# A change to a kernel

A Trainium2 kernel in raw Bass. Each change is traced through the code before it is run; then its result is given, and at the end why.

## The inputs

From the reference program:

~~~python
kernel_name = 'mk_xattn_ffn_d1_seqx_r8_78fb73'
~~~

The reference program's inputs, by name, type and shape:

~~~text
x: float32 [4, 256, 256]
itok_BxS_13_99985: int32 [4, 256]
ctx_2048: float32 [4, 256, 256]
L0_ffn_gate_w: float32 [1024, 256]
L0_ffn_gate_b: float32 [1024]
L0_ffn_val_w: float32 [1024, 256]
L0_ffn_val_b: float32 [1024]
L0_ffn_out_w: float32 [256, 1024]
L0_ffn_out_b: float32 [256]
~~~

## The kernel

This version passes the check below. Parts that the changes do not touch are left out, as marked.

~~~python
from contextlib import ExitStack
import numpy as np
import concourse.bass as bass
from concourse import mybir
ALU = mybir.AluOpType
ACT = mybir.ActivationFunctionType
AXIS_X = mybir.AxisListType.X
F32 = mybir.dt.float32
F32R = mybir.dt.float32r
BF16 = mybir.dt.bfloat16
I32 = mybir.dt.int32
P = 128
TOKENS, D = 1024, 256
E, F = 4, 256
HIDDEN = 4 * D
VOCAB = 12500
PER_EXPERT = VOCAB // E
TILES = TOKENS // P
GROUPS = 2
GT = TILES // GROUPS
GN = GT * P
KD = D // P
KH = HIDDEN // P
# ... lines 24 to 29 stand in the diff
CLIP = 1e-5
QMAX = 127.0
# ... lines 32 to 34 left out
def build(nc, x, ids, ctx_t, gate_t, val_t, out_t, gate_b, val_b, out_b, eye, out):
    with ExitStack() as stack:
        def sb(name, shape, dt):
            return stack.enter_context(nc.sbuf_tensor(name, shape, dt))
        def sem(name):
            return stack.enter_context(nc.semaphore(name))
        x_sb = sb("x_sb", [P, TILES, D], F32)
# ... lines 42 to 45 left out
        ctx_sb = sb("ctx_sb", [P, E, KD, F], F32)
        ctx_hi = sb("ctx_hi", [P, E, KD, F], F32R)
        ctx_lo = sb("ctx_lo", [P, E, KD, F], F32R)
        ge = sb("ge", [P, E - 1, TOKENS], BF16)
        mask = sb("mask", [P, E - 1, TOKENS], BF16)
        minus_half = sb("minus_half", [P, GT], F32)
        stats = sb("stats", [P, TILES, 6], F32)
        mean_var = sb("mean_var", [P, TILES, 2], F32)
        var_eps = sb("var_eps", [P, TILES], F32)
        rstd = sb("rstd", [P, TILES], F32)
        shift = sb("shift", [P, TILES], F32)
        shift2 = sb("shift2", [P, TILES], F32)
# ... lines 58 to 68 stand in the diff
        gamma = sb("gamma", [P, 3], F32)
        half = sb("half", [P, 3], F32)
        neg_half = sb("neg_half", [P, 3], F32)
# ... lines 72 to 82 stand in the diff
        x1b = sb("x1b", [P, TILES, D], F32)
        stats2 = sb("stats2", [P, TILES, 6], F32)
        mean_var2 = sb("mean_var2", [P, TILES, 2], F32)
        var_eps2 = sb("var_eps2", [P, TILES], F32)
# ... lines 87 to 95 left out
        qt = sb("qt", [P, TILES, KD + 1, P], BF16)
        gate_act = sb("gate_act", [P, 2, HIDDEN], F32)
        hid = sb("hid", [P, 2, HIDDEN], F32)
# ... lines 99 to 101 left out
        deq_out = sb("deq_out", [P, TILES], F32)
        hid_q = sb("hid_q", [P, 2, HIDDEN], BF16)
# ... lines 104 to 113 stand in the diff
        gamma_ps = [bank[7][:, i:i + 1] for i in range(3)]
        x_in = [sem(f"x_in{i}") for i in range(3)]
        ids_in = sem("ids_in")
        eye_in = sem("eye_in")
        ctx_in = [sem(f"ctx_in{e}") for e in range(E)]
        w_in = [sem(f"w_in{i}") for i in range(3)]
        bias_in = sem("bias_in")
# ... lines 121 to 126 left out
        shift_made = sem("shift_made")
        shift2_made = sem("shift2_made")
        deq_out_made = sem("deq_out_made")
        ln_chain = sem("ln_chain")
        var_ready = sem("var_ready")
        rstd_made = sem("rstd_made")
        h_made = sem("h_made")
        ht_done = sem("ht_done")
# ... lines 135 to 141 stand in the diff
        gu_made = sem("gu_made")
        gu_hi_made = sem("gu_hi_made")
        gu_lo_made = sem("gu_lo_made")
        y_done = sem("y_done")
        abs_summed = sem("abs_summed")
        w_total = sem("w_total")
        gamma_chain = sem("gamma_chain")
        gamma_made = sem("gamma_made")
        above_made = sem("above_made")
        w_q_made = sem("w_q_made")
        bias_chain = sem("bias_chain")
        bias_parts = sem("bias_parts")
        bias_placed = sem("bias_placed")
        x1_made = sem("x1_made")
        x1b_made = sem("x1b_made")
        var2_ready = sem("var2_ready")
# ... lines 158 to 172 left out
        hid_rounded = sem("hid_rounded")
        hid_q_made = sem("hid_q_made")
# ... lines 175 to 180 stand in the diff
        out_v = out.rearrange("(p j) d -> p j d", p=P)
        def in_group(g):
            return slice(g * GT, (g + 1) * GT)
        def flat(ap):
            return ap.rearrange("p a b -> p (a b)")
        block = stack.enter_context(nc.Block())
        @block.sync
        def _(sp):
            sp.dma_start(x_sb[:, 0:2, :], x_v[:, 0:2, :]).then_inc(x_in[0], 16)
            sp.dma_start(x_sb[:, 2:4, :], x_v[:, 2:4, :]).then_inc(x_in[1], 16)
# ... lines 191 to 212 stand in the diff
            sp.wait_ge(stored, 16 * TILES)
        @block.gpsimd
        def _(pool):
            pool.memset(minus_half[:, :], -0.5).then_inc(consts, 1)
            pool.memset(ones[:, :], 1.0).then_inc(consts, 1)
            pool.memset(bias_rows[:, :], 0.0).then_inc(consts, 1)
            def make_rstd(first, count, variance, result, ready, need, made):
                pool.wait_ge(ready, need)
# ... lines 221 to 231 stand in the diff
                pool.tensor_scalar(h2[:, j, :], h2[:, j, :], scale_x[:, j:j + 1], ROUND,
                                   ALU.mult, ALU.add).then_inc(h2_rounded, 1)
            def make_q(j):
                pool.wait_ge(h2_rounded, j + 1)
                pool.wait_ge(consts, 4)
                pool.tensor_scalar(q_ext[:, j, 0:D], h2[:, j, :], -ROUND, 1.0,
                                   ALU.add, ALU.mult).then_inc(q_made, 1)
            pool.wait_ge(consts, 1)
            make_rstd(0, 2, var_eps, rstd, var_ready, 1, rstd_made)
            make_rstd(2, 2, var_eps, rstd, var_ready, 2, rstd_made)
# ... lines 242 to 247 stand in the diff
                if e == 0:
                    pool.wait_ge(mask0_made, 1)
                elif e < E - 1:
# ... lines 251 to 270 stand in the diff
                pool.tensor_scalar(hid[:, j % 2, :], hid[:, j % 2, :], scale_h[:, j:j + 1], ROUND,
                                   ALU.mult, ALU.add).then_inc(hid_rounded, 1)
                pool.wait_ge(hid_rounded, j + 1)
                if j >= 2:
# ... lines 275 to 288 stand in the diff
            def split_ctx(e):
                act.wait_ge(ctx_in[e], 16)
                act.activation(ctx_hi[:, e, :, :], ctx_sb[:, e, :, :], ACT.Copy).then_inc(ctx_hi_made, 1)
            def split_ht(g, k):
                act.wait_ge(ht_done, KD * g + k + 1)
                act.activation(ht_hi[:, k, g * GN:(g + 1) * GN], ht_ps[k], ACT.Copy).then_inc(ht_hi_made, 1)
            def sum_weights(i, c):
                act.wait_ge(w_in[i], 16)
                if i + c:
                    act.wait_ge(abs_summed, 2 * i + c)
                act.activation(w_abs[:, :], w_sb[:, i, c * 1024:(c + 1) * 1024], ACT.Abs,
                               accum_out=w_sum[:, i, c:c + 1]).then_inc(abs_summed, 1)
            def norm(j, source, rs, sh, target, made):
                act.activation(target[:, j, :], source[:, j, :], ACT.Identity, scale=rs[:, j:j + 1],
                               bias=sh[:, j:j + 1]).then_inc(made, 1)
            def copy_qt(g, b):
                act.wait_ge(qt_done, 2 * g + b + 1)
                j = g * GT + 2 * b
                act.activation(qt[:, j:j + 2, :, :].rearrange("p j k t -> p (j k t)"),
                               flat(qt_ps[b]), ACT.Copy).then_inc(qt_made, 1)
            split_ctx(0)
            split_ctx(1)
            split_ht(0, 0)
            split_ht(0, 1)
# ... lines 313 to 350 stand in the diff
                        act.wait_ge(gv_done, CH * j + c + 1)
                        act.wait_ge(deq_made, j // GT + 1)
                        if j >= 2:
                            act.wait_ge(hid_made, CH * (j - 2) + c + 1)
                        act.activation(gate_act[:, j % 2, c * 512:(c + 1) * 512], gv_ps[2 * c], ACT.Silu,
                                       scale=deq[:, j, 0:1]).then_inc(gate_made, 1)
                    if c == 0 and j >= 2:
                        m = j - 2
                        act.wait_ge(hidt_done, m + 1)
# ... lines 360 to 368 stand in the diff
                        norm(t, x1, rstd2, shift2, h2, h2_made)
        @block.vector
        def _(dve):
            count = {"ln": 0}
# ... lines 373 to 379 stand in the diff
                before = count["ln"]
                for i, j in enumerate(tiles):
                    dve.wait_ge(ln_chain, before - len(tiles) + i + 1)
                    dve.bn_aggr(mv[:, j, :], st[:, j, :]).then_inc(ln_chain, 1)
                count["ln"] += len(tiles)
                dve.wait_ge(ln_chain, count["ln"])
                tiles = slice(tiles[0], tiles[-1] + 1)
                dve.tensor_scalar(ve[:, tiles], mv[:, tiles, 1], EPS, None, ALU.add).then_inc(ready, 1)
            def shift_of(g, mv, rs, sh, ready, need, made):
                dve.wait_ge(ready, need)
                tiles = in_group(g)
                dve.scalar_tensor_tensor(sh[:, tiles], mv[:, tiles, 0], -1.0, rs[:, tiles],
                                         ALU.mult, ALU.mult).then_inc(made, 1)
            def rest_ht(g, k):
                tokens = slice(g * GN, (g + 1) * GN)
                dve.wait_ge(ht_hi_made, KD * g + k + 1)
                dve.tensor_tensor(ht_lo[:, k, tokens], ht_ps[k], ht_hi[:, k, tokens].bitcast(F32),
                                  ALU.subtract).then_inc(ht_lo_made, 1)
# ... lines 398 to 404 stand in the diff
                                  ALU.is_ge).then_inc(ge_made, 1)
            def make_mask(e):
                dve.wait_ge(ge_made, e + 1)
                dve.tensor_tensor(mask[:, e, :], ge[:, e - 1, :], ge[:, e, :], ALU.subtract).then_inc(mask_made, 1)
            def make_gamma(i):
                dve.wait_ge(w_total, i + 1)
                dve.tensor_scalar(gamma[:, i:i + 1], gamma_ps[i], 1.0 / (HIDDEN * D), CLIP, ALU.mult,
                                  ALU.max).then_inc(gamma_chain, 1)
                dve.wait_ge(gamma_chain, i + 1)
                dve.tensor_scalar(half[:, i:i + 1], gamma[:, i:i + 1], 0.5, None, ALU.mult).then_inc(gamma_made, 1)
                dve.tensor_scalar(neg_half[:, i:i + 1], gamma[:, i:i + 1], -0.5, None, ALU.mult).then_inc(gamma_made, 1)
                dve.reciprocal(inv_gamma[:, i:i + 1], gamma[:, i:i + 1]).then_inc(gamma_made, 1)
            def find_above(i, c):
                dve.wait_ge(gamma_made, 3 * (i + 1))
                if i:
                    dve.wait_ge(w_q_made, 4 * i)
                part = slice(c * 1024, (c + 1) * 1024)
                dve.tensor_scalar(above[:, part], w_sb[:, i, part], half[:, i:i + 1], None,
                                  ALU.is_gt).then_inc(above_made, 1)
            def quantise(i, c):
                part = slice(c * 512, (c + 1) * 512)
                dve.wait_ge(above_made, 2 * i + c // 2 + 1)
                dve.scalar_tensor_tensor(w_q[:, i, part], w_sb[:, i, part], neg_half[:, i:i + 1], above[:, part],
# ... lines 428 to 451 stand in the diff
                dve.tensor_reduce(h2_max[:, tiles], h2[:, tiles, :], AXIS_X, ALU.max,
                                  apply_absolute_value=True).then_inc(scale_chain, 1)
            def scales_x(g):
                tiles = in_group(g)
                c = 7 * g + 2
                dve.wait_ge(scale_chain, c)
                dve.tensor_scalar(step_x[:, tiles], h2_max[:, tiles], CLIP, 1.0 / QMAX, ALU.max,
                                  ALU.mult).then_inc(scale_chain, 1)
                dve.wait_ge(scale_chain, c + 1)
                dve.reciprocal(scale_x[:, tiles], step_x[:, tiles]).then_inc(scale_x_made, 1)
                dve.wait_ge(consts, 4)
                dve.wait_ge(scale_x_made, g + 1)
                def spread(ap, n):
                    return ap[:, tiles].unsqueeze(2).to_broadcast([P, GT, n])
                dve.tensor_copy(q_ext[:, tiles, D:D + 3], spread(scale_x, 3)).then_inc(scale_chain, 1)
                dve.wait_ge(scale_chain, c + 2)
                dve.tensor_tensor(scale_r[:, tiles], scale_x[:, tiles], q_ext[:, tiles, D], ALU.subtract).then_inc(scale_chain, 1)
                dve.wait_ge(scale_chain, c + 3)
                dve.tensor_copy(q_ext[:, tiles, D + 3:D + 5], spread(scale_r, 2)).then_inc(scale_chain, 1)
                dve.wait_ge(scale_chain, c + 4)
                dve.tensor_tensor(scale_r2[:, tiles], scale_r[:, tiles], q_ext[:, tiles, D + 3], ALU.subtract).then_inc(scale_chain, 1)
                dve.wait_ge(scale_chain, c + 5)
                dve.tensor_copy(q_ext[:, tiles, D + 5], scale_r2[:, tiles]).then_inc(coef_made, 1)
                for i in range(2):
                    ins = dve.tensor_scalar(deq[:, tiles, i], step_x[:, tiles], gamma[:, i:i + 1], -1.0, ALU.mult, ALU.mult)
# ... lines 477 to 490 stand in the diff
                dve.wait_ge(x_in[i], 16)
                stats_of(tiles, x_sb, stats)
                variance_of(tiles, stats, mean_var, var_eps, var_ready)
            rest_ctx(0)
            for i, tiles in enumerate((first, second)):
                dve.wait_ge(rstd_made, i + 1)
                for j in tiles:
                    dve.tensor_scalar(h[:, j, :], x_sb[:, j, :], mean_var[:, j, 0:1], rstd[:, j:j + 1],
                                      ALU.subtract, ALU.mult).then_inc(h_made, 1)
# ... lines 500 to 575 stand in the diff
                dve.scalar_tensor_tensor(result[:, j, :], o_ps[j % 2], deq_out[:, j:j + 1], x1b[:, j, :],
                                         ALU.mult, ALU.add).then_inc(result_made, 1)
            for j in range(TILES):
                for c in range(CH):
                    dve.wait_ge(gate_made, CH * j + c + 1)
                    if j >= 2:
                        dve.wait_ge(hid_q_made, j - 1)
# ... lines 583 to 590 stand in the diff
                dve.wait_ge(hid_chain, 2 * j + 1)
                dve.tensor_scalar(step_h[:, j:j + 1], hid_max[:, j:j + 1], CLIP, 1.0 / QMAX, ALU.max,
                                  ALU.mult).then_inc(hid_chain, 1)
                dve.wait_ge(hid_chain, 2 * j + 2)
                dve.reciprocal(scale_h[:, j:j + 1], step_h[:, j:j + 1]).then_inc(scale_h_made, 1)
# ... lines 596 to 617 stand in the diff
                        if k == 0:
                            pe.wait_ge(h_made, g * GT + j + 1)
                        last = pe.transpose(ht_ps[k][:, j * P:(j + 1) * P],
                                            h[:, g * GT + j, k * P:(k + 1) * P], ident[:, :])
                    last.then_inc(ht_done, 1)
# ... lines 623 to 630 stand in the diff
                    for k in range(KD):
# ... lines 632 to 641 stand in the diff
                g, e, fb = unit(n)
                first, final = n % GU == 0, n % GU == GU - 1
# ... lines 644 to 658 stand in the diff
                for c in range(2):
                    last = pe.matmul(gamma_ps[i], ones[:, :], w_sum[:, i, c:c + 1], start=(c == 0), stop=(c == 1))
                last.then_inc(w_total, 1)
            def transpose_q(g, b):
                pe.wait_ge(q_made, g * GT + 2 * b + 2)
                pe.wait_ge(coef_made, g + 1)
                pe.wait_ge(ident_made, 1)
                pe.wait_ge(gamma_chain, 3)
                if g:
                    pe.wait_ge(qt_made, 2 * g)
                for j in range(2):
                    for k in range(KD + 1):
                        last = pe.transpose(qt_ps[b][:, j, k * P:(k + 1) * P],
                                            q_ext[:, g * GT + 2 * b + j, k * P:(k + 1) * P], ident_bf[:, :])
                last.then_inc(qt_done, 1)
# ... lines 674 to 685 stand in the diff
                for i in range(2):
                    for k in range(KD):
                        pe.matmul(gv_ps[2 * c + i], qt[:, j, k, :], gate_val[i][:, k, c * 512:(c + 1) * 512],
                                  start=(k == 0), stop=False)
                    last = pe.matmul(gv_ps[2 * c + i], qt[:, j, KD, :],
                                     bias_rows[:, i * HIDDEN + c * 512:i * HIDDEN + (c + 1) * 512],
                                     start=False, stop=True)
# ... lines 693 to 699 stand in the diff
                for k in range(KH):
                    last = pe.transpose(hidt_ps[j % 2][:, k, :], hid_q[:, j % 2, k * P:(k + 1) * P], ident_bf[:, :])
                last.then_inc(hidt_done, 1)
            def output(j):
                if j == 0:
# ... lines 705 to 736 stand in the diff
            for j in range(TILES):
                if j + 2 < TILES:
# ... lines 739 to 746 left out
def kernel(x, itok_BxS_13_99985, ctx_2048, L0_ffn_gate_w, L0_ffn_gate_b, L0_ffn_val_w, L0_ffn_val_b,
# ... lines 748 to 750 left out
    def lay(a):
        return np.ascontiguousarray(a)
    x, ids = np.asarray(x), np.asarray(itok_BxS_13_99985)
    ctx, gate, val, wo = (np.asarray(a) for a in (ctx_2048, L0_ffn_gate_w, L0_ffn_val_w, L0_ffn_out_w))
    arrays = {
        "x": lay(x.reshape(TOKENS, D)),
        "ids": lay(ids.reshape(P, TILES).T).reshape(TOKENS),
        "ctx_t": lay(ctx.transpose(0, 2, 1).reshape(E, KD, P, F).transpose(2, 0, 1, 3)),
# ... lines 759 to 766 stand in the diff
    nc = bacc.Bacc("TRN2", target_bir_lowering=False, num_devices=1)
    args = [nc.dram_tensor(name, a.shape, mybir.dt.from_np(a.dtype), kind="ExternalInput").ap()
            for name, a in arrays.items()]
    out = nc.dram_tensor("out", (TOKENS, D), F32, kind="ExternalOutput").ap()
    build(nc, *args, out)
    r = run_bass_kernel_spmd(nc, [arrays], core_ids=[0])
    return r.results[0]["out"].reshape(x.shape)
~~~

## The check

Each version is built for the chip and then run in the instruction-level simulator with its race detector on. The run must end, and the outputs must be finite and agree with the reference within bounds. A version can fail by a data race, a semaphore race, a deadlock, NaN or inf, wrong values, a read of memory that it has not written, or a refusal by the build. The simulator fills memory that was never written with NaN and refuses most reads of bytes that still belong to an earlier tile.

## Change 1, to the kernel above

~~~diff
--- before.py
+++ after.py
@@ -24,6 +24,9 @@
 FB = F // P
 UNITS = GROUPS * E * FB
 GU = E * FB
+RING = 4
+AHEAD = 3
+BC = 2 * HIDDEN // P
 QCOLS = D + P
 CH = HIDDEN // 512
 EPS = 1e-5
@@ -58,11 +61,9 @@
         h = sb("h", [P, TILES, D], F32)
         ht_hi = sb("ht_hi", [P, KD, TOKENS], F32R)
         ht_lo = sb("ht_lo", [P, KD, TOKENS], F32R)
-        silu = sb("silu", [P, 2, GN], F32)
-        silu_masked = sb("silu_masked", [P, 2, GN], F32)
-        gu = sb("gu", [P, 2, GN], F32)
-        gu_hi = sb("gu_hi", [P, 2, GN], F32R)
-        gu_lo = sb("gu_lo", [P, 2, GN], F32R)
+        gu = sb("gu", [P, RING, GN], F32)
+        gu_hi = sb("gu_hi", [P, RING, GN], F32R)
+        gu_lo = sb("gu_lo", [P, RING, GN], F32R)
         w_sb = sb("w_sb", [P, 3, 2048], F32)
         w_abs = sb("w_abs", [P, 1024], BF16)
         w_sum = sb("w_sum", [P, 3, 2], F32)
@@ -72,11 +73,11 @@
         inv_gamma = sb("inv_gamma", [P, 3], F32)
         above = sb("above", [P, 2048], BF16)
         w_q = sb("w_q", [P, 3, 2048], BF16)
-        bias_sb = sb("bias_sb", [P, 2, KH], F32)
-        bias_n = sb("bias_n", [P, 2, KH], F32)
-        bias_r = sb("bias_r", [P, 2, KH], F32)
-        bias_r2 = sb("bias_r2", [P, 2, KH], F32)
-        bias_part = sb("bias_part", [P, 3, 2, KH], BF16)
+        bias_sb = sb("bias_sb", [P, BC], F32)
+        bias_n = sb("bias_n", [P, BC], F32)
+        bias_r = sb("bias_r", [P, BC], F32)
+        bias_r2 = sb("bias_r2", [P, BC], F32)
+        bias_part = sb("bias_part", [P, 3, BC], BF16)
         bias_rows = sb("bias_rows", [P, 2 * HIDDEN], BF16)
         out_b_sb = sb("out_b_sb", [P, D], F32)
         x1 = sb("x1", [P, TILES, D], F32)
@@ -104,10 +105,10 @@
         hid_t = sb("hid_t", [P, 2, KH, P], BF16)
         result = sb("result", [P, TILES, D], F32)
         bank = [stack.enter_context(nc.psum_tensor(f"bank{i}", [P, 512], F32)) for i in range(8)]
-        y_ps = [bank[i][:, 0:D] for i in range(GT)]
-        gv_ps = [bank[i][:, :] for i in (4, 5, 0, 1)]
-        p_ps = [bank[4][:, :], bank[5][:, :]]
-        hidt_ps = [bank[2 + i][:, :].bitcast(BF16).rearrange("p (k t) -> p k t", k=KH) for i in range(2)]
+        y_ps = [bank[j // 2][:, j % 2 * D:(j % 2 + 1) * D] for j in range(GT)]
+        p_ps = [bank[2 + i][:, :] for i in range(RING)]
+        gv_ps = [bank[2 + i][:, :] for i in range(4)]
+        hidt_ps = [bank[i][:, :].bitcast(BF16).rearrange("p (k t) -> p k t", k=KH) for i in range(2)]
         ht_ps = [bank[6][:, :], bank[7][:, :]]
         qt_ps = [bank[6 + i][:, 0:QCOLS].bitcast(BF16).rearrange("p (j c) -> p j c", j=2) for i in range(2)]
         o_ps = [bank[6][:, 0:D], bank[7][:, 0:D]]
@@ -135,7 +136,7 @@
         ht_hi_made = sem("ht_hi_made")
         ht_lo_made = sem("ht_lo_made")
         ctx_hi_made = sem("ctx_hi_made")
-        ctx_lo_made = sem("ctx_lo_made")
+        ctx_lo_made = [sem(f"ctx_lo_made{e}") for e in range(E)]
         p_done = sem("p_done")
         silu_made = sem("silu_made")
         silu_masked_made = sem("silu_masked_made")
@@ -175,6 +176,7 @@
         hidt_done = sem("hidt_done")
         hidt_made = sem("hidt_made")
         o_done = sem("o_done")
+        scaled_made = sem("scaled_made")
         result_made = sem("result_made")
         stored = sem("stored")
         x_v = x.rearrange("(p j) d -> p j d", p=P)
@@ -191,22 +193,18 @@
             sp.dma_start(ident[:, :], eye).then_inc(eye_in, 16)
             sp.dma_start(ctx_sb[:, 0, :, :], ctx_t[:, 0, :, :]).then_inc(ctx_in[0], 16)
             sp.dma_start(ids_sb[:, :], ids.partition_broadcast(P)).then_inc(ids_in, 16)
+            sp.dma_start(x_sb[:, in_group(1), :], x_v[:, in_group(1), :]).then_inc(x_in[2], 16)
             for e in range(1, E):
                 sp.dma_start(ctx_sb[:, e, :, :], ctx_t[:, e, :, :]).then_inc(ctx_in[e], 16)
-            sp.dma_start(x_sb[:, in_group(1), :], x_v[:, in_group(1), :]).then_inc(x_in[2], 16)
             for i, w in enumerate((gate_t, val_t, out_t)):
                 sp.dma_start(w_sb[:, i, :], w).then_inc(w_in[i], 16)
-            sp.dma_start(bias_sb[:, 0, :], gate_b).then_inc(bias_in, 16)
-            sp.dma_start(bias_sb[:, 1, :], val_b).then_inc(bias_in, 16)
+            sp.dma_start(bias_sb[0:P // 2, :], gate_b).then_inc(bias_in, 16)
+            sp.dma_start(bias_sb[P // 2:P, :], val_b).then_inc(bias_in, 16)
             sp.dma_start(out_b_sb[:, :], out_b.partition_broadcast(P)).then_inc(out_b_in, 16)
             sp.wait_ge(bias_parts, 3)
             sp.wait_ge(consts, 3)
             for row, part in enumerate((0, 1, 2, 0, 1, 0)):
-                for i in range(2):
-                    sp.dma_start(
-                        bias_rows[row:row + 1, i * HIDDEN:(i + 1) * HIDDEN],
-                        bias_part[:, part, i, :],
-                    ).then_inc(bias_placed, 16)
+                sp.dma_start(bias_rows[row:row + 1, :], bias_part[:, part, :]).then_inc(bias_placed, 16)
             for j in range(TILES):
                 sp.wait_ge(result_made, j + 1)
                 sp.dma_start(out_v[:, j, :], result[:, j, :]).then_inc(stored, 16)
@@ -221,11 +219,18 @@
                 tiles = slice(first, first + count)
                 pool.tensor_tensor(result[:, tiles], variance[:, tiles], minus_half[:, 0:count],
                                    ALU.pow).then_inc(made, 1)
-            def make_x1b(g):
+            def make_x1b(j):
                 pool.wait_ge(out_b_in, 16)
-                for j in range(g * GT, (g + 1) * GT):
-                    pool.wait_ge(x1_made, j + 1)
-                    pool.tensor_tensor(x1b[:, j, :], x1[:, j, :], out_b_sb[:, :], ALU.add).then_inc(x1b_made, 1)
+                pool.wait_ge(x1_made, j // 2 + 1)
+                pool.tensor_tensor(x1b[:, j, :], x1[:, j, :], out_b_sb[:, :], ALU.add).then_inc(x1b_made, 1)
+            def rest_ctx(e):
+                pool.wait_ge(ctx_hi_made, e + 1)
+                pool.tensor_tensor(ctx_lo[:, e, :, :], ctx_sb[:, e, :, :], ctx_hi[:, e, :, :].bitcast(F32),
+                                   ALU.subtract).then_inc(ctx_lo_made[e], 1)
+            def add_result(j):
+                pool.wait_ge(scaled_made, j + 1)
+                pool.wait_ge(x1b_made, j + 1)
+                pool.tensor_tensor(result[:, j, :], result[:, j, :], x1b[:, j, :], ALU.add).then_inc(result_made, 1)
             def round_h2(j):
                 pool.wait_ge(scale_x_made, j // GT + 1)
                 pool.wait_ge(h2_made, j + 1)
@@ -242,6 +247,8 @@
             pool.memset(q_ext[:, :, D:QCOLS], 0.0).then_inc(consts, 1)
             pool.wait_ge(ge_made, 1)
             pool.tensor_scalar(mask[:, 0, :], ge[:, 0, :], -1.0, 1.0, ALU.mult, ALU.add).then_inc(mask0_made, 1)
+            rest_ctx(1)
+            make_rstd(GT, GT, var_eps, rstd, var_ready, 3, rstd_made)
             for n in range(UNITS):
                 g, e, fb = unit(n)
                 pool.wait_ge(silu_made, n + 1)
@@ -251,20 +258,20 @@
                     pool.wait_ge(mask_made, e)
                 else:
                     pool.wait_ge(ge_made, E - 1)
-                if n >= 2:
-                    pool.wait_ge(gu_made, n - 1)
                 tokens = slice(g * GN, (g + 1) * GN)
                 chosen = mask[:, e, tokens] if e < E - 1 else ge[:, E - 2, tokens]
-                pool.tensor_tensor(silu_masked[:, n % 2, :], silu[:, n % 2, :], chosen,
+                pool.tensor_tensor(gu[:, n % RING, :], gu[:, n % RING, :], chosen,
                                    ALU.mult).then_inc(silu_masked_made, 1)
-                if n == 2:
-                    make_rstd(GT, GT, var_eps, rstd, var_ready, 3, rstd_made)
-                if n == 10:
+                if n in (0, 2):
+                    rest_ctx(n // 2 + 2)
+                if n == 11:
                     make_rstd(0, GT, var_eps2, rstd2, var2_ready, 1, rstd2_made)
-                if n in (13, 14):
-                    for j in range(2 * (n - 13), 2 * (n - 12)):
-                        round_h2(j)
-                        make_q(j)
+                if n in (12, 13):
+                    make_x1b(2 * (n - 12))
+                    make_x1b(2 * (n - 12) + 1)
+            for j in range(GT):
+                round_h2(j)
+                make_q(j)
             make_rstd(GT, GT, var_eps2, rstd2, var2_ready, 2, rstd2_made)
             for j in range(TILES):
                 pool.wait_ge(scale_h_made, j + 1)
@@ -275,14 +282,16 @@
                     pool.wait_ge(hidt_done, j - 1)
                 pool.tensor_scalar(hid_q[:, j % 2, :], hid[:, j % 2, :], -ROUND, 1.0,
                                    ALU.add, ALU.mult).then_inc(hid_q_made, 1)
-                if j == 0:
-                    make_x1b(0)
                 if j == 1:
                     for t in range(GT, TILES):
                         round_h2(t)
                         make_q(t)
-                if j == 2:
-                    make_x1b(1)
+                if j in (2, 3, 4, 5):
+                    make_x1b(j + 2)
+                if j >= 3:
+                    add_result(j - 3)
+            for j in range(TILES - 3, TILES - 1):
+                add_result(j)
         @block.scalar
         def _(act):
             nc.scalar.preload_act_table(ACT.Silu)
@@ -313,38 +322,45 @@
             for n in range(UNITS + 1):
                 if n < UNITS:
                     act.wait_ge(p_done, n + 1)
-                    if n >= 2:
-                        act.wait_ge(silu_masked_made, n - 1)
-                    act.activation(silu[:, n % 2, :], p_ps[n % 2], ACT.Silu).then_inc(silu_made, 1)
+                    if n >= RING:
+                        act.wait_ge(gu_lo_made, n - RING + 1)
+                    act.activation(gu[:, n % RING, :], p_ps[n % RING], ACT.Silu).then_inc(silu_made, 1)
                 if n >= 1:
                     m = n - 1
                     act.wait_ge(gu_made, m + 1)
-                    if m >= 2:
-                        act.wait_ge(y_done, m - 1)
-                    act.activation(gu_hi[:, m % 2, :], gu[:, m % 2, :], ACT.Copy).then_inc(gu_hi_made, 1)
+                    if m >= RING:
+                        act.wait_ge(y_done, m - RING + 1)
+                    act.activation(gu_hi[:, m % RING, :], gu[:, m % RING, :], ACT.Copy).then_inc(gu_hi_made, 1)
                 if n == 0:
                     split_ctx(2)
                     split_ctx(3)
                 if n in (1, 2):
-                    sum_weights(0, n - 1)
-                if n in (3, 4):
                     act.wait_ge(shift_made, 1)
-                    for j in range(GT + 2 * (n - 3), GT + 2 * (n - 2)):
+                    for j in range(GT + 2 * (n - 1), GT + 2 * n):
                         norm(j, x_sb, rstd, shift, h, h_made)
+                if n == 3:
+                    sum_weights(0, 0)
+                    sum_weights(0, 1)
                 if n == 5:
+                    sum_weights(1, 0)
+                if n == 4:
                     split_ht(1, 0)
                     split_ht(1, 1)
-                if n in (6, 7):
-                    sum_weights(1, n - 6)
+                if n == 6:
+                    sum_weights(1, 1)
                 if n in (8, 9):
                     sum_weights(2, n - 8)
-                if n in (11, 12):
+                if n in (12, 13):
                     act.wait_ge(shift2_made, 1)
-                    for j in range(2 * (n - 11), 2 * (n - 10)):
+                    for j in range(2 * (n - 12), 2 * (n - 11)):
                         norm(j, x1, rstd2, shift2, h2, h2_made)
-                if n == 16:
-                    copy_qt(0, 0)
-                    copy_qt(0, 1)
+            copy_qt(0, 0)
+            copy_qt(0, 1)
+            def scale_output(j):
+                act.wait_ge(o_done, j + 1)
+                act.wait_ge(deq_out_made, j + 1)
+                act.activation(result[:, j, :], o_ps[j % 2], ACT.Copy,
+                               scale=deq_out[:, j:j + 1]).then_inc(scaled_made, 1)
             for j in range(TILES + 2):
                 for c in range(CH):
                     if j < TILES:
@@ -360,9 +376,11 @@
                         if m >= 2:
                             act.wait_ge(o_done, m - 1)
                         act.activation(hid_t[:, m % 2, :, :], hidt_ps[m % 2], ACT.Copy).then_inc(hidt_made, 1)
-                    if c == 0 and j == 2:
-                        copy_qt(1, 0)
-                        copy_qt(1, 1)
+                        if j == 2:
+                            copy_qt(1, 0)
+                            copy_qt(1, 1)
+                        if j >= 3:
+                            scale_output(j - 3)
                 if j == 0:
                     act.wait_ge(shift2_made, 2)
                     for t in range(GT, TILES):
@@ -373,7 +391,7 @@
             def stats_of(tiles, source, st, ready=None):
                 for j in tiles:
                     if ready is not None:
-                        dve.wait_ge(ready, j + 1)
+                        dve.wait_ge(ready, j // 2 + 1)
                     dve.bn_stats(st[:, j, :], source[:, j, :]).then_inc(ln_chain, 1)
                     count["ln"] += 1
             def variance_of(tiles, st, mv, ve, ready):
@@ -398,7 +416,7 @@
             def rest_ctx(e):
                 dve.wait_ge(ctx_hi_made, e + 1)
                 dve.tensor_tensor(flat(ctx_lo[:, e, :, :]), flat(ctx_sb[:, e, :, :]),
-                                  flat(ctx_hi[:, e, :, :]).bitcast(F32), ALU.subtract).then_inc(ctx_lo_made, 1)
+                                  flat(ctx_hi[:, e, :, :]).bitcast(F32), ALU.subtract).then_inc(ctx_lo_made[e], 1)
             def make_ge(i):
                 dve.wait_ge(ids_in, 16)
                 dve.tensor_scalar(ge[:, i, :], ids_sb[:, :], float((i + 1) * PER_EXPERT), None,
@@ -428,24 +446,27 @@
                                          ALU.is_lt, ALU.subtract).then_inc(w_q_made, 1)
             def split_bias():
                 dve.wait_ge(bias_in, 32)
+                dve.wait_ge(gamma_made, 6)
                 for i in range(2):
-                    dve.tensor_scalar(bias_n[:, i, :], bias_sb[:, i, :], inv_gamma[:, i:i + 1], -1.0,
+                    rows = slice(i * P // 2, (i + 1) * P // 2)
+                    dve.tensor_scalar(bias_n[rows, :], bias_sb[rows, :], inv_gamma[rows, i:i + 1], -1.0,
                                       ALU.mult, ALU.mult).then_inc(bias_chain, 1)
                 dve.wait_ge(bias_chain, 2)
-                dve.tensor_copy(bias_part[:, 0, :, :], bias_n[:, :, :]).then_inc(bias_parts, 1)
+                dve.tensor_copy(bias_part[:, 0, :], bias_n[:, :]).then_inc(bias_parts, 1)
                 dve.wait_ge(bias_parts, 1)
-                dve.tensor_tensor(bias_r[:, :, :], bias_n[:, :, :], bias_part[:, 0, :, :], ALU.subtract).then_inc(bias_chain, 1)
+                dve.tensor_tensor(bias_r[:, :], bias_n[:, :], bias_part[:, 0, :], ALU.subtract).then_inc(bias_chain, 1)
                 dve.wait_ge(bias_chain, 3)
-                dve.tensor_copy(bias_part[:, 1, :, :], bias_r[:, :, :]).then_inc(bias_parts, 1)
+                dve.tensor_copy(bias_part[:, 1, :], bias_r[:, :]).then_inc(bias_parts, 1)
                 dve.wait_ge(bias_parts, 2)
-                dve.tensor_tensor(bias_r2[:, :, :], bias_r[:, :, :], bias_part[:, 1, :, :], ALU.subtract).then_inc(bias_chain, 1)
+                dve.tensor_tensor(bias_r2[:, :], bias_r[:, :], bias_part[:, 1, :], ALU.subtract).then_inc(bias_chain, 1)
                 dve.wait_ge(bias_chain, 4)
-                dve.tensor_copy(bias_part[:, 2, :, :], bias_r2[:, :, :]).then_inc(bias_parts, 1)
+                dve.tensor_copy(bias_part[:, 2, :], bias_r2[:, :]).then_inc(bias_parts, 1)
             def add_y(g):
                 dve.wait_ge(y_done, GU * (g + 1))
-                for j in range(GT):
-                    t = g * GT + j
-                    dve.tensor_tensor(x1[:, t, :], x_sb[:, t, :], y_ps[j], ALU.add).then_inc(x1_made, 1)
+                for b in range(2):
+                    tiles = slice(g * GT + 2 * b, g * GT + 2 * b + 2)
+                    dve.tensor_tensor(flat(x1[:, tiles, :]), flat(x_sb[:, tiles, :]), bank[b][:, :],
+                                      ALU.add).then_inc(x1_made, 1)
             def find_max(g, half_of):
                 tiles = slice(g * GT + 2 * half_of, g * GT + 2 * half_of + 2)
                 dve.wait_ge(h2_made, tiles.stop)
@@ -477,14 +498,12 @@
                 ins.then_inc(deq_made, 1)
             def gu_unit(n):
                 dve.wait_ge(silu_masked_made, n + 1)
-                if n >= 2:
-                    dve.wait_ge(gu_lo_made, n - 1)
-                dve.tensor_tensor(gu[:, n % 2, :], silu_masked[:, n % 2, :], p_ps[n % 2], ALU.mult).then_inc(gu_made, 1)
+                dve.tensor_tensor(gu[:, n % RING, :], gu[:, n % RING, :], p_ps[n % RING], ALU.mult).then_inc(gu_made, 1)
             def lo_unit(n):
                 dve.wait_ge(gu_hi_made, n + 1)
-                if n >= 2:
-                    dve.wait_ge(y_done, n - 1)
-                dve.tensor_tensor(gu_lo[:, n % 2, :], gu[:, n % 2, :], gu_hi[:, n % 2, :].bitcast(F32),
+                if n >= RING:
+                    dve.wait_ge(y_done, n - RING + 1)
+                dve.tensor_tensor(gu_lo[:, n % RING, :], gu[:, n % RING, :], gu_hi[:, n % RING, :].bitcast(F32),
                                   ALU.subtract).then_inc(gu_lo_made, 1)
             first, second = [0, 1], [2, 3]
             for i, tiles in enumerate((first, second)):
@@ -500,76 +519,71 @@
             make_ge(0)
             rest_ht(0, 0)
             rest_ht(0, 1)
-            rest_ctx(1)
             dve.wait_ge(eye_in, 16)
             dve.tensor_copy(ident_bf[:, :], ident[:, :]).then_inc(ident_made, 1)
+            dve.wait_ge(x_in[2], 16)
+            stats_of([4, 5, 6, 7], x_sb, stats)
+            variance_of([4, 5, 6, 7], stats, mean_var, var_eps, var_ready)
             between = {
                 0: lambda: make_ge(1),
-                1: lambda: rest_ctx(2),
-                2: lambda: stats_of([6, 7], x_sb, stats),
-                3: lambda: make_ge(2),
-                4: lambda: find_above(0, 0),
-                5: lambda: quantise(0, 0),
-                6: lambda: rest_ht(1, 1),
-                7: lambda: quantise(0, 2),
-                8: lambda: find_above(1, 0),
-                9: lambda: stats_of(first, x1, stats2, x1_made),
-                10: lambda: variance_of([0, 1, 2, 3], stats2, mean_var2, var_eps2, var2_ready),
-                11: lambda: quantise(1, 1),
-                12: lambda: quantise(1, 3),
+                1: lambda: make_ge(2),
+                5: lambda: rest_ht(1, 1),
+                6: lambda: find_above(0, 1),
+                7: lambda: quantise(0, 1),
+                8: lambda: quantise(0, 3),
+                9: lambda: find_above(1, 1),
+                10: lambda: stats_of(first, x1, stats2, x1_made),
+                11: lambda: quantise(1, 0),
+                12: lambda: quantise(1, 2),
                 13: lambda: find_max(0, 1),
+                14: lambda: find_above(2, 0),
+                15: lambda: quantise(2, 0),
             }
             def behind(n):
                 if n == 0:
                     make_mask(1)
+                    shift_of(1, mean_var, rstd, shift, rstd_made, 3, shift_made)
                 if n == 1:
-                    dve.wait_ge(x_in[2], 16)
-                    stats_of([4, 5], x_sb, stats)
-                if n == 2:
-                    variance_of([4, 5, 6, 7], stats, mean_var, var_eps, var_ready)
-                    rest_ctx(3)
-                if n == 3:
                     make_mask(2)
+                if n == 4:
+                    rest_ht(1, 0)
+                if n == 5:
                     make_gamma(0)
-                if n == 4:
-                    find_above(0, 1)
-                if n == 5:
-                    rest_ht(1, 0)
+                    find_above(0, 0)
                 if n == 6:
-                    quantise(0, 1)
+                    quantise(0, 0)
                 if n == 7:
-                    quantise(0, 3)
+                    quantise(0, 2)
+                if n == 8:
                     make_gamma(1)
-                if n == 8:
+                    find_above(1, 0)
+                if n == 9:
                     add_y(0)
-                if n == 9:
+                if n == 10:
                     stats_of(second, x1, stats2, x1_made)
+                    variance_of([0, 1, 2, 3], stats2, mean_var2, var_eps2, var2_ready)
+                if n == 11:
                     split_bias()
-                if n == 10:
-                    find_above(1, 1)
-                    quantise(1, 0)
+                    quantise(1, 1)
                     shift_of(0, mean_var2, rstd2, shift2, rstd2_made, 1, shift2_made)
-                if n == 11:
-                    quantise(1, 2)
                 if n == 12:
                     find_max(0, 0)
                     make_gamma(2)
                 if n == 13:
                     scales_x(0)
+                    quantise(1, 3)
                 if n == 14:
-                    find_above(2, 0)
                     find_above(2, 1)
+                if n == 15:
+                    quantise(2, 1)
             for n in range(UNITS):
                 gu_unit(n)
-                if n == 3:
-                    shift_of(1, mean_var, rstd, shift, rstd_made, 3, shift_made)
                 if n in between:
                     between[n]()
                 lo_unit(n)
                 behind(n)
+            quantise(2, 2)
             add_y(1)
-            stats_of([4, 5, 6, 7], x1, stats2, x1_made)
-            variance_of([4, 5, 6, 7], stats2, mean_var2, var_eps2, var2_ready)
             def finish(j):
                 dve.wait_ge(o_done, j + 1)
                 dve.wait_ge(x1b_made, j + 1)
@@ -583,8 +597,6 @@
                     part = slice(c * 512, (c + 1) * 512)
                     dve.scalar_tensor_tensor(hid[:, j % 2, part], gv_ps[2 * c + 1], deq[:, j, 1:2],
                                              gate_act[:, j % 2, part], ALU.mult, ALU.mult).then_inc(hid_made, 1)
-                    if c == 0 and j >= 3:
-                        finish(j - 3)
                 dve.wait_ge(hid_made, CH * (j + 1))
                 dve.tensor_reduce(hid_max[:, j:j + 1], hid[:, j % 2, :], AXIS_X, ALU.max,
                                   apply_absolute_value=True).then_inc(hid_chain, 1)
@@ -596,22 +608,21 @@
                 dve.tensor_scalar(deq_out[:, j:j + 1], step_h[:, j:j + 1], gamma[:, 2:3], -1.0, ALU.mult,
                                   ALU.mult).then_inc(deq_out_made, 1)
                 if j == 0:
+                    stats_of([4, 5, 6, 7], x1, stats2, x1_made)
+                    variance_of([4, 5, 6, 7], stats2, mean_var2, var_eps2, var2_ready)
+                    quantise(2, 3)
                     shift_of(1, mean_var2, rstd2, shift2, rstd2_made, 2, shift2_made)
-                    for c in range(4):
-                        quantise(2, c)
                 if j == 1:
                     find_max(1, 0)
                     find_max(1, 1)
                     scales_x(1)
             dve.wait_ge(deq_out_made, TILES)
-            for j in range(TILES - 3, TILES):
-                finish(j)
+            finish(TILES - 1)
         @block.tensor
         def _(pe):
             def transpose_h(g):
                 if g:
                     pe.wait_ge(ht_lo_made, KD * g)
-                    pe.wait_ge(gamma_chain, 1)
                 pe.wait_ge(eye_in, 16)
                 for k in range(KD):
                     for j in range(GT):
@@ -623,8 +634,8 @@
             def product(n):
                 g, e, fb = unit(n)
                 tokens = slice(g * GN, (g + 1) * GN)
-                if n >= 2:
-                    pe.wait_ge(gu_made, n - 1)
+                if n >= RING:
+                    pe.wait_ge(gu_made, n - RING + 1)
                 pe.wait_ge(ctx_hi_made, e + 1)
                 terms = ((ctx_hi, ht_hi), (ctx_lo, ht_hi), (ctx_hi, ht_lo))
                 for i, (w, moving) in enumerate(terms):
@@ -632,10 +643,10 @@
                         if i == 0:
                             pe.wait_ge(ht_hi_made, KD * g + k + 1)
                         if i == 1:
-                            pe.wait_ge(ctx_lo_made, e + 1)
+                            pe.wait_ge(ctx_lo_made[e], 1)
                         if i == 2:
                             pe.wait_ge(ht_lo_made, KD * g + k + 1)
-                        last = pe.matmul(p_ps[n % 2], w[:, e, k, fb * P:(fb + 1) * P], moving[:, k, tokens],
+                        last = pe.matmul(p_ps[n % RING], w[:, e, k, fb * P:(fb + 1) * P], moving[:, k, tokens],
                                          start=(i + k == 0), stop=(i == 2 and k == KD - 1))
                 last.then_inc(p_done, 1)
             def project(n):
@@ -644,15 +655,18 @@
                 pe.wait_ge(gu_lo_made, n + 1)
                 for j in range(GT):
                     if first and g:
-                        pe.wait_ge(x1_made, j + 1)
+                        pe.wait_ge(x1_made, j // 2 + 1)
                     tokens = slice(j * P, (j + 1) * P)
-                    pe.matmul(y_ps[j], gu_hi[:, n % 2, tokens], ctx_hi[:, e, fb, :], start=first, stop=False)
-                    pe.matmul(y_ps[j], gu_hi[:, n % 2, tokens], ctx_lo[:, e, fb, :], start=False, stop=False)
-                    last = pe.matmul(y_ps[j], gu_lo[:, n % 2, tokens], ctx_hi[:, e, fb, :], start=False, stop=final)
+                    pe.matmul(y_ps[j], gu_hi[:, n % RING, tokens], ctx_hi[:, e, fb, :],
+                              start=first and j % 2 == 0, stop=False, skip_group_check=True)
+                    pe.matmul(y_ps[j], gu_hi[:, n % RING, tokens], ctx_lo[:, e, fb, :],
+                              start=False, stop=False, skip_group_check=True)
+                    last = pe.matmul(y_ps[j], gu_lo[:, n % RING, tokens], ctx_hi[:, e, fb, :],
+                                     start=False, stop=final and j % 2 == 1, skip_group_check=True)
                 last.then_inc(y_done, 1)
             def total_weights(i):
                 pe.wait_ge(abs_summed, 2 * (i + 1))
-                pe.wait_ge(ht_lo_made, KD * GROUPS if i else KD)
+                pe.wait_ge(ht_lo_made, KD * GROUPS)
                 if i == 2:
                     pe.wait_ge(gamma_chain, 2)
                 pe.wait_ge(consts, 2)
@@ -674,12 +688,10 @@
             gate_val = [w_q[:, i, :].rearrange("p (k n) -> p k n", k=KD) for i in range(2)]
             w_out = w_q[:, 2, :].rearrange("p (k n) -> p k n", k=KH)
             def gate_value(j, c):
-                if j == 0 and c == 0:
-                    pe.wait_ge(gu_made, UNITS)
+                if j == 0:
+                    pe.wait_ge(gu_made, UNITS - 2 + 2 * c)
                     pe.wait_ge(w_q_made, 8)
-                    pe.wait_ge(bias_placed, 16 * 12)
-                elif j == 0:
-                    pe.wait_ge(x1_made, GT + 2)
+                    pe.wait_ge(bias_placed, 16 * 6)
                 else:
                     pe.wait_ge(hid_made, CH * (j - 1) + c + 1)
                 pe.wait_ge(qt_made, j // 2 + 1)
@@ -693,7 +705,7 @@
                 last.then_inc(gv_done, 1)
             def transpose_hidden(j):
                 if j < 2:
-                    pe.wait_ge(x1_made, TILES)
+                    pe.wait_ge(x1_made, TILES // 2)
                 else:
                     pe.wait_ge(hidt_made, j - 1)
                 pe.wait_ge(hid_q_made, j + 1)
@@ -705,32 +717,31 @@
                     pe.wait_ge(w_q_made, 12)
                     pe.wait_ge(qt_made, 2 * GROUPS)
                 if j >= 2:
-                    pe.wait_ge(result_made, j - 1)
+                    pe.wait_ge(scaled_made, j - 1)
                 pe.wait_ge(hidt_made, j + 1)
                 for k in range(KH):
                     last = pe.matmul(o_ps[j % 2], hid_t[:, j % 2, k, :], w_out[:, k, :],
                                      start=(k == 0), stop=(k == KH - 1))
                 last.then_inc(o_done, 1)
             transpose_h(0)
-            product(0)
-            product(1)
-            for n in range(UNITS - 1):
-                if n + 2 < UNITS:
-                    product(n + 2)
+            for n in range(AHEAD):
+                product(n)
+            for n in range(UNITS):
+                if n + AHEAD < UNITS:
+                    product(n + AHEAD)
                 project(n)
-                if n == 2:
+                if n == 1:
+                    transpose_h(1)
+                if n == 3:
                     total_weights(0)
-                if n == 3:
-                    transpose_h(1)
                 if n == 6:
                     total_weights(1)
                 if n == 9:
                     total_weights(2)
-                if n == 13:
+                if n == 14:
                     transpose_q(0, 0)
                     transpose_q(0, 1)
             gate_value(0, 0)
-            project(UNITS - 1)
             gate_value(0, 1)
             gate_value(1, 0)
             gate_value(1, 1)
@@ -759,8 +770,8 @@
         "gate_t": lay(gate.T.reshape(KD, P, HIDDEN).transpose(1, 0, 2)).reshape(P, KD * HIDDEN),
         "val_t": lay(val.T.reshape(KD, P, HIDDEN).transpose(1, 0, 2)).reshape(P, KD * HIDDEN),
         "out_t": lay(wo.T.reshape(KH, P, D).transpose(1, 0, 2)).reshape(P, KH * D),
-        "gate_b": lay(np.asarray(L0_ffn_gate_b).reshape(P, KH)),
-        "val_b": lay(np.asarray(L0_ffn_val_b).reshape(P, KH)),
+        "gate_b": lay(np.asarray(L0_ffn_gate_b).reshape(P // 2, BC)),
+        "val_b": lay(np.asarray(L0_ffn_val_b).reshape(P // 2, BC)),
         "out_b": lay(np.asarray(L0_ffn_out_b)),
         "eye": np.eye(P, dtype=np.float32),
     }
~~~

### Trace

1. Hunks in order.
- Constants: RING=4, AHEAD=3, BC=16.
- SBUF: `silu` and `silu_masked` go; `gu`, `gu_hi`, `gu_lo` get 4 slots. Bias tiles become [P, 16].
- PSUM: `y_ps` in banks 0-1 (two tiles each), `p_ps` and `gv_ps` in banks 2-5, `hidt_ps` in banks 0-1.
- Semaphores: `ctx_lo_made` becomes a list; `scaled_made` is new.
- SP: x group 1 loads earlier; bias DMAs drop from 12 to 6.
- Pool: takes `rest_ctx(1..3)`, per-tile `make_x1b`, `add_result`; masks `gu` in place.
- ACT: ring waits, moved weight sums and norms, new `scale_output`.
- DVE: `add_y` two tiles at a time, work rescheduled, only `finish(TILES - 1)` kept.
- PE: three products ahead, shared-bank `start` flags, moved `transpose_h(1)` and `transpose_q(0, b)`.
- Host: bias arrays become (64, 16).

2. Does the `gu` ring get overwritten early? ACT writes slot n%4 after `act.wait_ge(gu_lo_made, n - RING + 1)`. At n=4 that is 1, so `lo_unit(0)` has read slot 0. It had itself waited `gu_hi_made`, so ACT's copy was finished too. At n=15 the wait is 12, covering unit 11. `gu_hi` and `gu_lo` wait `y_done` n-3, so the projection of the slot's earlier unit is over. Closed.

3. `p_ps`: `product(n)` waits `gu_made` n-3, so DVE has finished bank 2+n%4, and ACT's Silu came before the mask that DVE waits for. `gate_value(0,0)` uses banks 2 and 3 after gu_made 14 (units 12 and 13). `gate_value(0,1)` uses banks 4 and 5 after 16. Closed.

4. Do two y groups in one bank spoil each other? `start=first and j % 2 == 0`: tile 0 clears the bank's bits; tile 1's first matmul finds clear bits in columns 256-511 and overwrites. The Trainium skill's PSUM page gives exactly this idiom for disjoint columns. For g=1, bank 0 waits x1_made 1 and bank 1 waits 2. `hidt_ps` reuses these banks after x1_made 4. Closed.

5. Bank 7: `transpose_h(1)` lost its gamma wait, but the gamma sums now follow it behind `pe.wait_ge(ht_lo_made, KD * GROUPS)`. Can `total_weights(1)` meet DVE's read in `make_gamma(0)`? It follows `project(6)`, which waits gu_lo_made 7. `lo_unit(6)` comes after `behind(5)`, where DVE waits gamma_chain 1. Ordered. `total_weights(2)` waits gamma_chain 2, and `transpose_q` waits 3.

6. Does PE stall at `total_weights(0)` after `project(3)`? It needs ht_lo_made 4, given at `between[5]`. `gu_unit(5)` needs product(5), issued at PE n=2. `split_ht(1,*)` at ACT n=4 needs h_made 8 from ACT n=1,2, fed by `shift_of(1)` in `behind(0)` and Pool's third rstd before unit 0. No cycle. `project(8)` needs `add_y(0)` in `behind(9)`; product(10), needed by ACT's pass that makes gu_hi(9), is issued at PE n=7. No cycle.

7. `transpose_q(0,b)` after `project(14)` needs Pool past unit 15. product(15) was issued at n=12, and silu(15) needs gu_lo_made 12. Pool then rounds h2 with scales from `behind(13)`. Clear.

8. Weight quantisation counts: four quantises of matrix 0 finish at `between[8]`, before `find_above(1,0)` asks w_q_made 4. Eight are done by `behind(13)`, before `find_above(2,0)`. `quantise(2,3)` gives 12. LayerNorm 2 of group 1: Pool waits var2_ready 2, which DVE gives in j=0 before needing rstd2_made 2. Clear.

9. Bias: element p*16+c puts gate in 0-1023 and val in 1024-2047, matching `bias_rows` columns. Rows 64-127 use gamma 1 through `rows`, with scalar and tensor on the same start partition. Six DMAs give 96 = 16*6. Closed.

10. `ctx_lo_made`: DVE makes e=0, Pool e=1..3; each has its own semaphore, so one engine cannot satisfy the wait for another's slice. Pool's operands in the new work are all in SBUF. Net SBUF growth is about 4 KiB (+12 for rings, -8 removed). Some declarations are left out, so the total cannot be formed.

11. Output tail. ACT's `scale_output` runs for j=3..9, so outputs 0..6. Pool's `add_result` runs 0..4 in the loop, then 5 and 6. Each ends `.then_inc(result_made, 1)`. DVE's `finish(7)` also ends `.then_inc(result_made, 1)`. SP waits `result_made, j + 1` and stores tile j. Can DVE's increment stand in for one of Pool's?

12. `finish(7)` waits deq_out_made 8, o_done 8 and x1b_made 8. `output(7)` waits `scaled_made, j - 1` = 6 and hidt_made 8. ACT at j=9 first makes hidt copy 7, then `scale_output(6)`. So PE may run `output(7)` while ACT scales tile 6. scaled_made 6 says ACT wrote tile 5; it says nothing about Pool's `add_result(5)` or `add_result(6)`.

13. Does x1b_made 8 order them? No: `make_x1b(7)` is at Pool j=5, before `add_result(2)`. Pool's last adds may be pending when DVE increments. With 6 from Pool and 1 from DVE, `sp.wait_ge(result_made, 7)` passes and SP stores `result[:, 6, :]` while Pool may still be writing it. If Pool is slower, the same substitution reaches tile 5. No printed wait puts DVE's increment after Pool's seventh. The question from step 11 becomes the finding.

14. `h_made` also has two engines, DVE for 0-3 and ACT for 4-7. ACT's norms follow shift_made from DVE, issued after `rest_ht(0,*)`, whose inputs passed h_made 4. So shared increments are ordered there; `result_made` lacks such an order. PSUM at the tail: `finish(7)` reads bank 7 and `scale_output(6)` bank 6, so no collision.

15. Ranking: the rings, shared banks and schedule close. The one fault is `result_made`, raised by Pool and DVE with no order between them, so SP's wait for 7 can be met by different increments. The unfinished store of tile 6 is its consequence. The forecast is a semaphore race reported on `result_made`, with a data race on `result` as the next likeliest form.

Verdict before the run: it fails with a semaphore race (chance of passing: 6 in 100).

### Result

The version failed with a semaphore race.

~~~text
SemaphoreRace: DVE (I-952) increments semaphore 174:result_made from 7 to 8 and is not ordered after SP (I-84)'s wait for it >= 5, which can be met by Pool (I-289) (incremented it to 5) and also by this update: on hardware the wait may pass after either.
~~~

## Trying a fix

Steps 11 to 13 found this fault. DVE (I-952) is `finish(TILES - 1)`, raising `result_made` from 7 to 8; Pool (I-289) is the fifth `add_result`, and SP (I-84) waits for >= 5 before storing tile 4. The repair gives DVE's tile a semaphore of its own, `last_made`.

~~~diff
--- before.py
+++ after.py
@@ -179,4 +179,5 @@
         scaled_made = sem("scaled_made")
         result_made = sem("result_made")
+        last_made = sem("last_made")
         stored = sem("stored")
         x_v = x.rearrange("(p j) d -> p j d", p=P)
@@ -207,5 +208,8 @@
                 sp.dma_start(bias_rows[row:row + 1, :], bias_part[:, part, :]).then_inc(bias_placed, 16)
             for j in range(TILES):
-                sp.wait_ge(result_made, j + 1)
+                if j < TILES - 1:
+                    sp.wait_ge(result_made, j + 1)
+                else:
+                    sp.wait_ge(last_made, 1)
                 sp.dma_start(out_v[:, j, :], result[:, j, :]).then_inc(stored, 16)
             sp.wait_ge(stored, 16 * TILES)
@@ -589,5 +593,5 @@
                 dve.wait_ge(x1b_made, j + 1)
                 dve.scalar_tensor_tensor(result[:, j, :], o_ps[j % 2], deq_out[:, j:j + 1], x1b[:, j, :],
-                                         ALU.mult, ALU.add).then_inc(result_made, 1)
+                                         ALU.mult, ALU.add).then_inc(last_made, 1)
             for j in range(TILES):
                 for c in range(CH):
~~~

`result_made` now rises only from Pool, seven times in tile order, and SP waits for 1 to 7 on it. Tile 7 waits for `last_made` 1, raised once by DVE, so neither engine can stand in for the other. The cost is one more semaphore next to number 174, below the 256 of the core. The reported increment is the kernel's last from DVE, so most of the run lay behind it; a hidden fault in the reused banks or the left-out lines is the remaining risk. Chance of passing: 88 in 100.

The patched version passed the check.

The pass confirms that the shared count on `result_made` was the only fault the check finds in this version; the patched version was not run on a chip. The patch cures the fault: SP waits on Pool's count for tiles 0 to 6 and on `last_made` for tile 7. It gives up one more semaphore, but neither DVE's `finish(TILES - 1)` nor any overlap, and adds no wait between Pool and DVE.

## Why change 1 failed

The message names the missing order after SP's wait. The full rule is this: where one engine's increment is meant to meet a wait, another engine's that could also meet it must be ordered after that wait, or after the increments that the wait counted.

Before the change DVE's `finish` alone raised `result_made`, in tile order. A chip could be harmed: by the code, SP could store tile 4 before x1b is added to it (not run).

The trace in hindsight. Steps 11 to 13 decided it, and they hold. Step 13 stopped at tiles 6 and 5; recounted, the exposure starts at tile 4. o_done 8 needs hid_q_made 8, which Pool gives at j=7, after `add_result(3)` but before `add_result(4)`, so only four Pool increments are sure to precede DVE's. The patched version retains the rings, shared y banks and bias layout, which settles those doubts for the check. The trace named no second fault apart from the store of an unfinished tile, and the run showed none.

To carry over. When part of a producer loop moves to another engine, look for a counting semaphore that both engines now raise. For each wait on it, every increment that the wait is not meant to count but that could also meet it must be ordered after the wait, or after the increments that the wait counts.
